# Start-up of the GNN kernel: staged zeroing of the scatter tables, a reduced set count for the first groups, and a reordered vector prologue

A Trainium2 kernel in raw Bass, reviewed for correctness before it was run.

## The reference

~~~python
import numpy as np
import jax
import jax.numpy as jnp
def _softmax(x, axis=-1):
    return jax.nn.softmax(x, axis=axis)
def _gelu(x):
    return jax.nn.gelu(x, approximate=True)
def _silu(x):
    return jax.nn.silu(x)
def _sigmoid(x):
    return jax.nn.sigmoid(x)
def _layernorm(x, axis=-1, eps=1e-05):
    m = jnp.mean(x, axis=axis, keepdims=True)
    v = jnp.var(x, axis=axis, keepdims=True)
    return (x - m) / jnp.sqrt(v + eps)
def _scatter_add(tgt, idx, src, axis=0):
    return tgt.at[idx].add(src)
def _segment_sum(src, seg, n):
    return jax.ops.segment_sum(src, seg, n)
kernel_name = 'mk_gnn_preln_d1_gnn_r8_cea355'
def setup_inputs(seed: int=0):
    np.random.seed(seed)
    _w = jnp.asarray
    def _rec_inputs():
        import jax
        import jax.numpy as jnp
        _gk = jax.random.key(seed)
        x = -0.0005121 + 1.001 * jax.random.normal(jax.random.fold_in(_gk, 1), (6250, 64), jnp.float32)
        _s = jax.random.randint(jax.random.fold_in(_gk, 2), (100000,), 0, 6250, jnp.int32)
        _d = jax.random.randint(jax.random.fold_in(_gk, 3), (100000,), 0, 6250, jnp.int32)
        _loop = jnp.arange(6250, dtype=jnp.int32)
        src = jnp.concatenate([_s, _d, _loop])
        dst = jnp.concatenate([_d, _s, _loop])
        _o = jnp.argsort(dst, stable=True)
        src = src[_o]
        dst = dst[_o]
        edge_attr_64 = 0.000189758 + 1.00013 * jax.random.normal(jax.random.fold_in(_gk, 12), (206250, 64), jnp.float32)
        return (x, src, dst, edge_attr_64)
    x, src, dst, edge_attr_64 = _rec_inputs()
    def _L0_gnn_setup():
        import jax, jax.numpy as jnp
        import numpy as np
        N_NODES = 6250
        N_EDGES = 100000
        D_NODE = 64
        D_EDGE = 64
        D_H = 128
        D_U = 32
        D_OUT = 64
        N_GRAPHS = 16
        key = jax.random.key(seed)
        ks = jax.random.split(key, 16)
        x = jax.random.normal(ks[0], (N_NODES, D_NODE), dtype=jnp.float32)
        edge_index = jax.random.randint(ks[1], (2, N_EDGES), 0, N_NODES, dtype=jnp.int64)
        edge_attr = jax.random.normal(ks[2], (N_EDGES, D_EDGE), dtype=jnp.float32)
        u = jax.random.normal(ks[3], (N_GRAPHS, D_U), dtype=jnp.float32)
        batch = jnp.sort(jax.random.randint(ks[4], (N_NODES,), 0, N_GRAPHS, dtype=jnp.int64))
        s = 0.05
        W1 = jax.random.normal(ks[5], (D_H, D_NODE + D_EDGE), dtype=jnp.float32) * s
        b1 = jax.random.normal(ks[6], (D_H,), dtype=jnp.float32) * s
        W2 = jax.random.normal(ks[7], (D_H, D_H), dtype=jnp.float32) * s
        b2 = jax.random.normal(ks[8], (D_H,), dtype=jnp.float32) * s
        Wa = jax.random.normal(ks[9], (D_H, D_NODE + D_H + D_U), dtype=jnp.float32) * s
        ba = jax.random.normal(ks[10], (D_H,), dtype=jnp.float32) * s
        Wb = jax.random.normal(ks[11], (D_OUT, D_H), dtype=jnp.float32) * s
        bb = jax.random.normal(ks[12], (D_OUT,), dtype=jnp.float32) * s
        return {'x': x, 'edge_index': edge_index, 'edge_attr': edge_attr, 'u': u, 'batch': batch, 'W1': W1, 'b1': b1, 'W2': W2, 'b2': b2, 'Wa': Wa, 'ba': ba, 'Wb': Wb, 'bb': bb}
    _L0_gnn_all = _L0_gnn_setup()
    _L0_gnn_in = {k: v for k, v in _L0_gnn_all.items() if k in ('u', 'W1', 'b1', 'W2', 'b2', 'Wa', 'ba', 'Wb', 'bb')}
    del _L0_gnn_all
    return {'x': x, 'src': src, 'dst': dst, 'edge_attr_64': edge_attr_64, 'L0_gnn_u': _L0_gnn_in['u'], 'L0_gnn_W1': _L0_gnn_in['W1'], 'L0_gnn_b1': _L0_gnn_in['b1'], 'L0_gnn_W2': _L0_gnn_in['W2'], 'L0_gnn_b2': _L0_gnn_in['b2'], 'L0_gnn_Wa': _L0_gnn_in['Wa'], 'L0_gnn_ba': _L0_gnn_in['ba'], 'L0_gnn_Wb': _L0_gnn_in['Wb'], 'L0_gnn_bb': _L0_gnn_in['bb']}
def reference(x, src, dst, edge_attr_64, L0_gnn_u, L0_gnn_W1, L0_gnn_b1, L0_gnn_W2, L0_gnn_b2, L0_gnn_Wa, L0_gnn_ba, L0_gnn_Wb, L0_gnn_bb):
    import jax
    import jax.numpy as jnp
    def _L0_gnn_ref(x, edge_index, edge_attr, u, batch, W1, b1, W2, b2, Wa, ba, Wb, bb):
        import jax, jax.numpy as jnp
        import numpy as np
        N_NODES = 6250
        N_EDGES = 100000
        D_NODE = 64
        D_EDGE = 64
        D_H = 128
        D_U = 32
        D_OUT = 64
        N_GRAPHS = 16
        row, col = (edge_index[0], edge_index[1])
        h = jnp.concatenate([x[col], edge_attr], axis=1)
        h = jax.nn.relu(h @ W1.T + b1)
        h = jax.nn.relu(h @ W2.T + b2)
        n = x.shape[0]
        summed = jax.ops.segment_sum(h, row, num_segments=n)
        cnt = jax.ops.segment_sum(jnp.ones((h.shape[0],), dtype=h.dtype), row, num_segments=n)
        agg = summed / jnp.maximum(cnt, 1.0)[:, None]
        z = jnp.concatenate([x, agg, u[batch]], axis=1)
        z = jax.nn.relu(z @ Wa.T + ba)
        return z @ Wb.T + bb
    edge_index = jnp.stack([src, dst])
    batch0 = jnp.zeros((6250,), jnp.int32)
    h = jnp.maximum(_layernorm(x, axis=-1), 0.0)
    x = x + _L0_gnn_ref(h, edge_index, edge_attr_64, L0_gnn_u, batch0, L0_gnn_W1, L0_gnn_b1, L0_gnn_W2, L0_gnn_b2, L0_gnn_Wa, L0_gnn_ba, L0_gnn_Wb, L0_gnn_bb)
    return x
_drawn_inputs = setup_inputs
def setup_inputs(seed=0):
    import zlib
    import numpy as np
    out = dict(_drawn_inputs(seed))
    spreads = {}
    factors = {'edge_attr_64': 8.0,
     'L0_gnn_W1': 7.856,
     'L0_gnn_b1': 37.884,
     'L0_gnn_W2': 3.677,
     'L0_gnn_b2': 37.737,
     'L0_gnn_ba': 8.0,
     'L0_gnn_bb': 4.922}
    for name, (base, spread) in spreads.items():
        noise = np.random.default_rng([zlib.crc32(name.encode()), seed]).standard_normal(out[name].shape)
        drawn = base * np.exp(spread * noise) if base else spread * noise
        out[name] = jnp.asarray(drawn.astype(out[name].dtype))
    for name, factor in factors.items():
        out[name] = (out[name] * factor).astype(out[name].dtype)
    return out
~~~

## The kernel before

This version passed the check below.

~~~python
import concourse.bass as bass
from concourse import mybir
from contextlib import ExitStack
N, E, D, H, DU = 6250, 206250, 64, 128, 32
P = 128
TILE = 128
TPG = 4
GE = TILE * TPG
UNROLL = 8
STEPS = -(-E // (GE * UNROLL))
NG = -(-E // GE)
NT = NG * TPG
PAIRS = -(-NG // 2)
WIN = 64
GPP = 4
RB = -(-N // (P * 4)) * 4
NROWS = P * RB
RCH = 4
NCH = RB // RCH
HALVES = [(0, 7), (7, NCH)]
C = H + 1
SCRAP = N
GRING, GLEAD = 4, 3
NACC = 4
OLAG = 8
NSETS = 4
EPS = 1e-5
assert NG <= P * GPP and N + P < NROWS and N + WIN <= NROWS
def build(nc, x, src_cols, dst_cols, src_rows, dst_rows, ea, u, w1t, b1, w2t, b2, wat, ba, wbt, bb, out):
    f32, bf16, i32 = mybir.dt.float32, mybir.dt.bfloat16, mybir.dt.int32
    ALU = mybir.AluOpType
    ACT = mybir.ActivationFunctionType
    AX = mybir.AxisListType
    ds = bass.ds
    table = nc.dram_tensor("p_table", (NROWS, H), f32, kind="Internal").ap()
    sums = nc.dram_tensor("sums", (NSETS * NROWS, C), f32, kind="Internal").ap()
    ctx = ExitStack()
    with ctx:
        def sb(name, shape, dt):
            return ctx.enter_context(nc.sbuf_tensor(name, shape, dt))
        def sem(name):
            return ctx.enter_context(nc.semaphore(name))
        x_sb = sb("x_sb", [P, RB, D], f32)
        h_sb = sb("h_sb", [P, RB, D], f32)
        o_sb = h_sb
        hT = sb("hT", [P, NCH, RCH // 2, P], f32)
        sq = sb("sq", [P, RB, D], f32)
        RW = GPP * GE
        KC = RCH * C
        regA = sb("regA", [P, max(2 * RW, 4 * 2 * GE + 4 * TPG * C + GRING * TPG * H)], f32)
        src_ri = regA[:, 0:RW].bitcast(i32).rearrange("p (b e) -> p b e", e=GE)
        src_rf = regA[:, 0:RW].rearrange("p (b e) -> p b e", e=GE)
        dst_ri = regA[:, RW:2 * RW].bitcast(i32).rearrange("p (b e) -> p b e", e=GE)
        R = regA[:, 0:4 * 2 * GE].rearrange("p (q e) -> p q e", q=UNROLL)
        o1 = 4 * 2 * GE
        scat = regA[:, o1:o1 + 4 * TPG * C].rearrange("p (s t c) -> p s t c", s=4, c=C)
        o2 = o1 + 4 * TPG * C
        X = regA[:, o2:o2 + GRING * TPG * H].rearrange("p (s t f) -> p s t f", s=GRING, f=H)
        regB = sb("regB", [P, max(RB * H, NACC * NSETS * KC)], f32)
        p_sb = regB[:, 0:RB * H].rearrange("p (r f) -> p r f", f=H)
        SA = regB[:, 0:NACC * NSETS * KC].rearrange("p (s k c) -> p s k c", s=NACC, k=NSETS)
        srcH = sb("srcH", [P, GPP, GE], bf16)
        srcL = sb("srcL", [P, GPP, GE], bf16)
        dstR = sb("dstR", [P, GPP, GE], bf16)
        far = sq.rearrange("p r f -> p (r f)")[:, 0:RW // 2].bitcast(bf16)
        srcI = sb("srcI", [P, NT], i32)
        srcF = sb("srcF", [P, NT], f32)
        home = sb("home", [P, NT], f32)
        toscrap = sb("toscrap", [P, NT], f32)
        dstI = sb("dstI", [P, NT], i32)
        base = sb("base", [1, P * GPP], i32)
        L = sb("L", [P, UNROLL, H], f32)
        S = sb("S", [P, 4, TPG, TILE], f32)
        h1 = sb("h1", [P, 2, GE], f32)
        h2 = sb("h2", [P, 2, TPG, C], f32)
        cnt = sb("cnt", [P, UNROLL, TPG], f32)
        extra = sb("extra", [P, 2, TPG], f32)
        idx = sb("idx", [P, UNROLL, TPG], i32)
        gidx = sb("gidx", [P, GRING, TPG], i32)
        zeros = sb("zeros", [P, C * 10], f32)
        ident = sb("ident", [P, P], f32)
        tri = sb("tri", [P, P], f32)
        onesf = sb("onesf", [P, P], f32)
        onesb = sb("onesb", [P, P], bf16)
        sel = sb("sel", [P, P], bf16)
        winrow = sb("winrow", [P, 1], f32)
        oh_row = sb("oh_row", [P, 1], f32)
        scrapc = sb("scrapc", [P, 1], f32)
        epsc = sb("epsc", [P, 1], f32)
        midc = sb("midc", [P, 2], f32)
        tabrow = sb("tabrow", [P, TPG], f32)
        w1x = sb("w1x", [P, 2, H], f32)
        w2 = sb("w2", [H, H], f32)
        wax = sb("wax", [P, 2, H], f32)
        waa = sb("waa", [H, H], f32)
        wau = sb("wau", [DU, H], f32)
        wb = sb("wb", [H, D], f32)
        u0 = sb("u0", [DU, 1], f32)
        b1b = sb("b1b", [P, H], f32)
        b2b = sb("b2b", [P, H], f32)
        b2w = sb("b2w", [P, 2, H], f32)
        b2p = sb("b2p", [P, 3, H], bf16)
        b2R = sb("b2R", [P, TPG, H], bf16)
        bac = sb("bac", [H, 1], f32)
        biasz = sb("biasz", [H, 1], f32)
        bbb = sb("bbb", [P, D], f32)
        stat = sb("stat", [P, 5, RB], f32)
        viol = sb("viol", [P, 6], f32)
        mode = sb("mode", [1, 1], i32)
        rc = sb("rc", [P, 2, RCH], f32)
        def take(width, at=[0]):
            at[0] += width
            return regA[:, at[0] - width:at[0]]
        s2 = take(2 * 2 * KC).rearrange("p (s k) -> p s k", s=2)
        s1 = take(KC)
        agg = take(2 * GE).rearrange("p (s r f) -> p s r f", s=2, f=H)
        aggT = take(2 * GE).rearrange("p (s e) -> p s e", s=2)
        zT = take(2 * GE).rearrange("p (s e) -> p s e", s=2)
        bank = ctx.enter_context(nc.psum_tensor("bank", [P, 8, 512], f32))
        psDst, psSrc = bank[:, 0, :], bank[:, 1, :]
        def psL1(s):
            return bank[:, 2 + s, :]
        def psL2(s):
            return bank[:, 4 + s, :]
        psSum = bank[:, 6:8, 0:2 * C]
        x_in = [sem(f"x_in{n}") for n in range(2)]
        src_rows_in = sem("src_rows_in")
        dst_rows_in = sem("dst_rows_in")
        src_cols_in = sem("src_cols_in")
        dst_cols_in = sem("dst_cols_in")
        base_in = sem("base_in")
        w1_in = sem("w1_in")
        w2_in = sem("w2_in")
        b2_in = sem("b2_in")
        wz_in = sem("wz_in")
        consts = sem("consts")
        zeroed = sem("zeroed")
        sums_zeroed = sem("sums_zeroed")
        dve_step = sem("dve_step")
        act_step = sem("act_step")
        ln_centred = sem("ln_centred")
        ln_squared = sem("ln_squared")
        ln_var = sem("ln_var")
        ln_std = sem("ln_std")
        h_ready = sem("h_ready")
        hT_psum = sem("hT_psum")
        hT_ready = sem("hT_ready")
        p_psum = sem("p_psum")
        p_ready = sem("p_ready")
        table_stored = sem("table_stored")
        far_ready = sem("far_ready")
        viol_sum = sem("viol_sum")
        mode_ready = sem("mode_ready")
        src_high = sem("src_high")
        srcL_ready = sem("srcL_ready")
        dstR_ready = sem("dstR_ready")
        srcF_ready = sem("srcF_ready")
        toscrap_ready = sem("toscrap_ready")
        home_ready = sem("home_ready")
        sel_ready = sem("sel_ready")
        b2_ready = sem("b2_ready")
        xbb_ready = sem("xbb_ready")
        zb_psum = sem("zb_psum")
        biasz_ready = sem("biasz_ready")
        ea_in = [sem(f"ea_in{q}") for q in range(4)]
        win_in = [sem(f"win_in{q}") for q in range(UNROLL)]
        bcast_done = sem("bcast_done")
        oh_ready = sem("oh_ready")
        mask_ready = sem("mask_ready")
        extra_ready = sem("extra_ready")
        idx_ready = sem("idx_ready")
        l1_done = sem("l1_done")
        h1_ready = sem("h1_ready")
        l2_done = sem("l2_done")
        h2_ready = sem("h2_ready")
        sum_done = sem("sum_done")
        scat_ready = sem("scat_ready")
        added = [sem(f"added{k}") for k in range(NSETS)]
        gidx_ready = sem("gidx_ready")
        gathered = [sem(f"gathered{s}") for s in range(GRING)]
        acc_in = [sem(f"acc_in{s}") for s in range(NACC)]
        s2_done = sem("s2_done")
        s1_done = sem("s1_done")
        agg_ready = sem("agg_ready")
        aggT_psum = sem("aggT_psum")
        aggT_ready = sem("aggT_ready")
        z_psum = sem("z_psum")
        z_ready = sem("z_ready")
        o_psum = sem("o_psum")
        o_ready = sem("o_ready")
        stored = sem("stored")
        block = ctx.enter_context(nc.Block())
        def live(i, j):
            return not isinstance(i, int) or 0 <= UNROLL * i + j < NG
        def wait(eng, s, value):
            if not isinstance(value, int) or value > 0:
                eng.wait_ge(s, value)
        def run_steps(eng, step, lead, lag):
            for j in range(-lead, UNROLL):
                step(0, j)
            with eng.Fori(1, STEPS - 1) as i:
                for j in range(UNROLL):
                    step(i, j)
            for j in range(UNROLL + lag):
                step(STEPS - 1, j)
        @block.sync
        def _(sp):
            x_v = x.rearrange("(p r) f -> p r f", p=P)
            for n, (c0, c1) in enumerate(HALVES):
                sp.dma_start(x_sb[:, RCH * c0:RCH * c1, :], x_v[:, RCH * c0:RCH * c1, :]).then_inc(x_in[n], 16)
            sp.dma_start(dst_ri, dst_rows).then_inc(dst_rows_in, 16)
            sp.dma_start(src_ri, src_rows).then_inc(src_rows_in, 16)
            sp.wait_ge(consts, 12)
            for q in range(2):
                sp.dma_start(w1x[q * D:(q + 1) * D, q, :], w1t[0:D, :]).then_inc(w1_in, 16)
            sp.dma_start(b1b[:, :], b1.partition_broadcast(P)).then_inc(w1_in, 16)
            sp.dma_start(L[0:D, :, :], w1t[D:2 * D, :].unsqueeze(1).broadcast_to([D, UNROLL, H])).then_inc(w2_in, 16)
            sp.dma_start(w2[:, :], w2t).then_inc(w2_in, 16)
            with nc.allow_non_contiguous_dma("first dst of each group"):
                sp.dma_start(base[0:1, :], dst_rows[:, :, 0:1].rearrange("(a s) b o -> a (s b o)", a=1)).then_inc(base_in, 16)
            def zero(k):
                sp.dma_start(sums[k * NROWS // 2:(k + 1) * NROWS // 2, :].rearrange("(p a b) c -> p a (b c)", p=P, b=2),
                             zeros[:, 0:2 * C].unsqueeze(1).broadcast_to([P, RB // 4, 2 * C])).then_inc(sums_zeroed, 16)
            def store_p(n):
                c0, c1 = HALVES[n]
                sp.wait_ge(p_ready, c1)
                sp.dma_start(table_v[:, RCH * c0:RCH * c1, :], p_sb[:, RCH * c0:RCH * c1, :]).then_inc(table_stored, 16)
            table_v = table.rearrange("(p r) f -> p r f", p=P)
            sp.wait_ge(zeroed, 1)
            for k in range(4):
                zero(k)
            store_p(0)
            store_p(1)
            sp.wait_ge(srcL_ready, 1)
            sp.wait_ge(dstR_ready, 1)
            sp.wait_ge(base_in, 16)
            sp.wait_ge(w2_in, 32)
            def step(i, j):
                if not live(i, j):
                    return
                g = UNROLL * i + j
                if j % 2 == 0:
                    wait(sp, l1_done, g - UNROLL + 2)
                    sp.dma_start(R[0:D, j:j + 2, :], ea[ds(4 * i + j // 2, 1)].rearrange("o f (q e) -> (o f) q e", q=2)).then_inc(ea_in[j // 2], 16)
                wait(sp, l1_done, g - UNROLL + 1)
                wait(sp, table_stored, 32)
                row = sp.value_load(base[0:1, ds(g, 1)], min_val=0, max_val=N - 1)
                sp.dma_start(L[D:P, j, :], table[ds(row, WIN), :]).then_inc(win_in[j], 16)
                if isinstance(i, int) and i == 0 and j % 2 == 1:
                    zero(4 + j // 2)
            run_steps(sp, step, 0, 0)
            for k in range(NSETS):
                sp.wait_ge(added[k], 16 * -(-(NT - k) // NSETS))
            sums_v = sums.rearrange("(k p r) c -> p k (r c)", k=NSETS, p=P)
            out_v = out.rearrange("(p r) f -> p r f", p=P)
            for c in range(NCH + OLAG):
                if c < NCH:
                    wait(sp, s2_done, c - NACC + 1)
                    sp.dma_start(SA[:, c % NACC, :, :], sums_v[:, :, c * KC:(c + 1) * KC]).then_inc(acc_in[c % NACC], 16)
                if c >= OLAG:
                    n = c - OLAG
                    sp.wait_ge(o_ready, n + 1)
                    sp.dma_start(out_v[:, RCH * n:RCH * (n + 1), :], o_sb[:, RCH * n:RCH * (n + 1), :]).then_inc(stored, 16)
            sp.wait_ge(stored, 16 * NCH)
        @block.gpsimd
        def _(pool):
            nc.gpsimd.memset(ident[:, :], 0.0).then_inc(consts, 1)
            nc.gpsimd.memset(tri[:, :], 1.0).then_inc(consts, 1)
            nc.gpsimd.memset(onesf[:, :], 1.0).then_inc(consts, 1)
            nc.gpsimd.memset(onesb[:, :], 1.0).then_inc(consts, 1)
            nc.gpsimd.memset(h2[:, :, :, H:C], 1.0).then_inc(consts, 1)
            nc.gpsimd.memset(w1x[:, :, :], 0.0).then_inc(consts, 1)
            nc.gpsimd.memset(wax[:, :, :], 0.0).then_inc(consts, 1)
            nc.gpsimd.iota(winrow[:, :], [[0, 1]], base=-D, channel_multiplier=1, allow_small_or_imprecise_dtypes=True).then_inc(consts, 1)
            nc.gpsimd.iota(scrapc[:, :], [[0, 1]], base=SCRAP, channel_multiplier=1, allow_small_or_imprecise_dtypes=True).then_inc(consts, 1)
            nc.gpsimd.iota(tabrow[:, :], [[NROWS, TPG]], base=0, channel_multiplier=0, allow_small_or_imprecise_dtypes=True).then_inc(consts, 1)
            pool.wait_ge(consts, 10)
            nc.gpsimd.affine_select(out=ident[:, :], in_=ident[:, :], compare_op=ALU.not_equal, fill=1.0, base=0,
                                    pattern=[[-1, P]], channel_multiplier=1).then_inc(consts, 1)
            nc.gpsimd.affine_select(out=tri[:, :], in_=tri[:, :], compare_op=ALU.is_ge, fill=0.0, base=0,
                                    pattern=[[-1, P]], channel_multiplier=1).then_inc(consts, 1)
            pool.wait_ge(consts, 12)
            pool.wait_ge(ln_centred, 2)
            pool.wait_ge(wz_in, 16 * 8)
            nc.gpsimd.tensor_tensor(x_sb[:, :, :], x_sb[:, :, :], bbb[:, :].unsqueeze(1).broadcast_to([P, RB, D]), ALU.add).then_inc(xbb_ready, 1)
            pool.wait_ge(src_high, 2)
            nc.gpsimd.tensor_tensor(srcL[:, :, :], src_rf, srcH[:, :, :], ALU.subtract).then_inc(srcL_ready, 1)
            pool.wait_ge(srcF_ready, 1)
            nc.gpsimd.tensor_tensor(home[:, :].rearrange("p (g t) -> p g t", t=TPG), srcF[:, :].rearrange("p (g t) -> p g t", t=TPG),
                                    tabrow[:, :].unsqueeze(1).broadcast_to([P, NG, TPG]), ALU.add).then_inc(home_ready, 1)
            pool.wait_ge(mode_ready, 1)
            pool.wait_ge(table_stored, 32)
            pool.wait_ge(sums_zeroed, 16 * 2 * NSETS)
            nought = pool.alloc_register("nought")
            bound = pool.alloc_register("bound")
            pool.wait_ge(zeroed, 1)
            pool.reg_load(nought, zeros[0:1, 0:1].bitcast(i32))
            def step(i, j, general):
                if general and live(i, j + GLEAD):
                    s = (j + GLEAD) % GRING
                    n = UNROLL * i + j + GLEAD
                    wait(pool, gathered[s], 16 * TPG * (UNROLL // GRING * i + (j + GLEAD) // GRING))
                    wait(pool, l1_done, n - GRING + 1)
                    nc.gpsimd.tensor_copy(gidx[:, s, :], dstI[:, ds(TPG * n, TPG)]).then_inc(gidx_ready, 1)
                    pool.wait_ge(gidx_ready, n + 1)
                    pool.reg_add(bound, nought, NROWS - 1)
                    for t in range(TPG):
                        nc.gpsimd.indirect_dma_start(out=X[:, s, t, :], out_offset=None, in_=table,
                                                     in_offset=bass.IndirectOffsetOnAxis(ap=gidx[:, s, t:t + 1], axis=0), bounds_check=bound).then_inc(gathered[s], 16)
                if not live(i, j) or j < 0:
                    return
                g = UNROLL * i + j
                for t in range(TPG):
                    k = (TPG * j + t) % NSETS
                    wait(pool, added[k], 16 * (UNROLL * TPG // NSETS * i + (TPG * j + t) // NSETS))
                    if t == 0:
                        pool.wait_ge(idx_ready, g + 1)
                        pool.wait_ge(scat_ready, g + 1)
                    pool.reg_add(bound, nought, NSETS * NROWS - 1)
                    nc.gpsimd.indirect_dma_start(out=sums, out_offset=bass.IndirectOffsetOnAxis(ap=idx[:, j, t:t + 1], axis=0),
                                                 in_=scat[:, j % 4, t, :], in_offset=None, bounds_check=bound,
                                                 compute_op=ALU.add).then_inc(added[k], 16)
            general = pool.value_load(mode[0:1, 0:1], min_val=0, max_val=1)
            with pool.If(general == 0):
                run_steps(pool, lambda i, j: step(i, j, False), 0, 0)
            with pool.If(general == 1):
                nc.gpsimd.dma_start(dstI[:, :], dst_cols).then_inc(dst_cols_in, 16)
                pool.wait_ge(dst_cols_in, 16)
                run_steps(pool, lambda i, j: step(i, j, True), GLEAD, 0)
            for c in range(NCH):
                s = c % NACC
                pool.wait_ge(acc_in[s], 16 * (c // NACC + 1))
                wait(pool, s1_done, c - 1)
                nc.gpsimd.tensor_tensor(s2[:, c % 2, :], SA[:, s, 0:2, :].rearrange("p k c -> p (k c)"), SA[:, s, 2:4, :].rearrange("p k c -> p (k c)"), ALU.add).then_inc(s2_done, 1)
        @block.scalar
        def _(act):
            act.dma_start(b2b[:, :], b2.partition_broadcast(P)).then_inc(b2_in, 16)
            act.dma_start(srcI[:, :], src_cols).then_inc(src_cols_in, 16)
            act.wait_ge(consts, 12)
            for q in range(2):
                act.dma_start(wax[q * D:(q + 1) * D, q, :], wat[0:D, :]).then_inc(wz_in, 16)
            act.dma_start(waa[:, :], wat[D:D + H, :]).then_inc(wz_in, 16)
            act.dma_start(wau[:, :], wat[D + H:D + H + DU, :]).then_inc(wz_in, 16)
            act.dma_start(wb[:, :], wbt).then_inc(wz_in, 16)
            with nc.allow_non_contiguous_dma("two columns of a float per partition"):
                act.dma_start(u0[:, :], u[0:1, :].rearrange("a k -> k a")).then_inc(wz_in, 16)
                act.dma_start(bac[:, :], ba.rearrange("(k a) -> k a", a=1)).then_inc(wz_in, 16)
            act.dma_start(bbb[:, :], bb.partition_broadcast(P)).then_inc(wz_in, 16)
            act.wait_ge(ln_centred, 1)
            (a0, a1), (a2, a3) = [(RCH * c0, RCH * c1) for c0, c1 in HALVES]
            nc.scalar.activation(sq[:, a0:a1, :], h_sb[:, a0:a1, :], ACT.Square).then_inc(ln_squared, 1)
            act.wait_ge(ln_centred, 2)
            nc.scalar.activation(sq[:, a2:a3, :], h_sb[:, a2:a3, :], ACT.Square).then_inc(ln_squared, 1)
            act.wait_ge(ln_var, 1)
            nc.scalar.activation(stat[:, 2, a0:a1], stat[:, 1, a0:a1], ACT.Sqrt, bias=epsc[:, :], scale=1.0 / D).then_inc(ln_std, 1)
            act.wait_ge(ln_var, 2)
            nc.scalar.activation(stat[:, 2, a2:a3], stat[:, 1, a2:a3], ACT.Sqrt, bias=epsc[:, :], scale=1.0 / D).then_inc(ln_std, 1)
            act.wait_ge(src_rows_in, 16)
            nc.scalar.activation(srcH[:, :, :], src_ri, ACT.Copy).then_inc(src_high, 1)
            act.wait_ge(src_high, 1)
            nc.scalar.activation(src_rf, src_ri, ACT.Copy).then_inc(src_high, 1)
            for c in range(NCH):
                act.wait_ge(hT_psum, c + 1)
                nc.scalar.activation(hT[:, c, :, :], bank[:, c % 2, 0:RCH // 2 * P].rearrange("p (q e) -> p q e", e=P), ACT.Copy).then_inc(hT_ready, 1)
            act.wait_ge(dstR_ready, 1)
            act.wait_ge(zeroed, 4)
            nc.scalar.activation(far, dstR[:, :, :].rearrange("p b e -> p (b e)"), ACT.Abs, bias=midc[:, 0:1]).then_inc(act_step, 1)
            act.wait_ge(act_step, 1)
            nc.scalar.activation(far, far, ACT.Relu, bias=midc[:, 1:2], accum_out=viol[:, 1:2]).then_inc(far_ready, 1)
            act.wait_ge(far_ready, 1)
            act.wait_ge(src_cols_in, 16)
            nc.scalar.activation(srcF[:, :], srcI[:, :], ACT.Copy).then_inc(srcF_ready, 1)
            act.wait_ge(srcF_ready, 1)
            act.wait_ge(consts, 12)
            nc.scalar.activation(toscrap[:, :], srcF[:, :], ACT.Identity, bias=scrapc[:, :], scale=-1.0).then_inc(toscrap_ready, 1)
            act.wait_ge(zb_psum, 1)
            nc.scalar.activation(biasz[:, :], bank[:, 6, 0:1], ACT.Identity, bias=bac[:, :]).then_inc(biasz_ready, 1)
            def step(i, j):
                if live(i, j):
                    g = UNROLL * i + j
                    act.wait_ge(l1_done, g + 1)
                    wait(act, l2_done, g - 1)
                    nc.scalar.activation(h1[:, j % 2, :], psL1(j % 2), ACT.Relu).then_inc(h1_ready, 1)
                if live(i, j - 1):
                    g = UNROLL * i + j - 1
                    act.wait_ge(l2_done, g + 1)
                    wait(act, sum_done, g - 1)
                    nc.scalar.activation(h2[:, (j - 1) % 2, :, 0:H], psL2((j - 1) % 2).rearrange("p (t f) -> p t f", t=TPG), ACT.Relu).then_inc(h2_ready, 1)
                if live(i, j - 2):
                    g = UNROLL * i + j - 2
                    act.wait_ge(sum_done, g + 1)
                    for t in range(TPG):
                        n = TPG * (j - 2 - 4) + t
                        wait(act, added[n % NSETS], 16 * (UNROLL * TPG // NSETS * i + n // NSETS + 1))
                    nc.scalar.activation(scat[:, (j - 2) % 4, :, :].rearrange("p (a t) c -> p a (t c)", a=2), psSum, ACT.Copy).then_inc(scat_ready, 1)
            run_steps(act, step, 0, 2)
            for c in range(NCH + 2):
                if c < NCH:
                    act.wait_ge(aggT_psum, c + 1)
                    if c >= 2:
                        act.wait_ge(z_psum, c - 1)
                    nc.scalar.activation(aggT[:, c % 2, :], bank[:, c % 2, :], ACT.Copy).then_inc(aggT_ready, 1)
                if 1 <= c <= NCH:
                    act.wait_ge(z_psum, c)
                    if c >= 3:
                        act.wait_ge(o_psum, c - 2)
                    nc.scalar.activation(zT[:, (c - 1) % 2, :], bank[:, 2 + (c - 1) % 2, :], ACT.Relu, bias=biasz[:, :]).then_inc(z_ready, 1)
        @block.vector
        def _(dve):
            V = nc.vector
            count = [0]
            def link(ins):
                count[0] += 1
                ins.then_inc(dve_step, 1)
                dve.wait_ge(dve_step, count[0])
            half = (WIN - 1) / 2
            V.memset(zeros[:, :], 0.0).then_inc(zeroed, 1)
            V.memset(epsc[:, :], EPS).then_inc(zeroed, 1)
            V.memset(midc[:, 0:1], -half)
            V.memset(midc[:, 1:2], -half - 0.5).then_inc(zeroed, 1)
            V.memset(viol[:, :], 0.0).then_inc(zeroed, 1)
            for n, (c0, c1) in enumerate(HALVES):
                r0, r1 = RCH * c0, RCH * c1
                dve.wait_ge(x_in[n], 16)
                link(V.tensor_reduce(stat[:, 0, r0:r1], x_sb[:, r0:r1, :], axis=AX.X, op=ALU.add))
                link(V.tensor_scalar(stat[:, 3, r0:r1], stat[:, 0, r0:r1], 1.0 / D, None, ALU.mult))
                V.tensor_tensor(h_sb[:, r0:r1, :], x_sb[:, r0:r1, :], stat[:, 3, r0:r1].unsqueeze(2).broadcast_to([P, r1 - r0, D]), ALU.subtract).then_inc(ln_centred, 1)
            for n, (c0, c1) in enumerate(HALVES):
                r0, r1 = RCH * c0, RCH * c1
                dve.wait_ge(ln_squared, n + 1)
                V.tensor_reduce(stat[:, 1, r0:r1], sq[:, r0:r1, :], axis=AX.X, op=ALU.add).then_inc(ln_var, 1)
            for n, (c0, c1) in enumerate(HALVES):
                r0, r1 = RCH * c0, RCH * c1
                dve.wait_ge(ln_std, n + 1)
                link(V.reciprocal(stat[:, 4, r0:r1], stat[:, 2, r0:r1]))
                V.scalar_tensor_tensor(out=h_sb[:, r0:r1, :], in0=h_sb[:, r0:r1, :], scalar=0.0, in1=stat[:, 4, r0:r1].unsqueeze(2).broadcast_to([P, r1 - r0, D]),
                                       op0=ALU.max, op1=ALU.mult).then_inc(h_ready, 1)
            dve.wait_ge(dst_rows_in, 16)
            V.tensor_tensor(dstR[:, :, :], dst_ri, dst_ri[:, :, 0:1].broadcast_to([P, GPP, GE]), ALU.subtract).then_inc(dstR_ready, 1)
            dve.wait_ge(consts, 12)
            dve.wait_ge(b2_in, 16)
            V.tensor_copy(sel[:, :], ident[:, :]).then_inc(sel_ready, 1)
            link(V.tensor_copy(b2p[:, 0, :], b2b[:, :]))
            link(V.tensor_tensor(b2w[:, 0, :], b2b[:, :], b2p[:, 0, :], ALU.subtract))
            link(V.tensor_copy(b2p[:, 1, :], b2w[:, 0, :]))
            link(V.tensor_tensor(b2w[:, 1, :], b2w[:, 0, :], b2p[:, 1, :], ALU.subtract))
            link(V.tensor_copy(b2p[:, 2, :], b2w[:, 1, :]))
            link(V.tensor_scalar(b2w[:, 0, :], b2p[:, 0, :], ident[:, 0:1], None, ALU.mult))
            link(V.scalar_tensor_tensor(out=b2w[:, 1, :], in0=b2p[:, 1, :], scalar=ident[:, 1:2], in1=b2w[:, 0, :], op0=ALU.mult, op1=ALU.add))
            link(V.scalar_tensor_tensor(out=b2w[:, 0, :], in0=b2p[:, 2, :], scalar=ident[:, 2:3], in1=b2w[:, 1, :], op0=ALU.mult, op1=ALU.add))
            V.tensor_copy(b2R[:, :, :], b2w[:, 0, :].unsqueeze(1).broadcast_to([P, TPG, H])).then_inc(b2_ready, 1)
            dve.wait_ge(w1_in, 48)
            for c in range(NCH):
                dve.wait_ge(p_psum, c + 1)
                V.tensor_tensor(p_sb[:, RCH * c:RCH * (c + 1), :], bank[:, 2 + c % 2, :].rearrange("p (r f) -> p r f", r=RCH),
                                b1b[:, :].unsqueeze(1).broadcast_to([P, RCH, H]), ALU.add).then_inc(p_ready, 1)
            dve.wait_ge(viol_sum, 1)
            link(V.tensor_scalar(viol[:, 2:3], bank[:, 7, 0:1], 0.0, None, ALU.is_gt))
            V.tensor_copy(mode[0:1, 0:1], viol[0:1, 2:3]).then_inc(mode_ready, 1)
            link(V.scalar_tensor_tensor(out=oh_row[:, :], in0=viol[:, 2:3], scalar=-1e6, in1=winrow[:, :], op0=ALU.mult, op1=ALU.add))
            dve.wait_ge(srcF_ready, 1)
            dve.wait_ge(toscrap_ready, 1)
            dve.wait_ge(home_ready, 1)
            def step(i, j):
                if live(i, j):
                    g = UNROLL * i + j
                    dve.wait_ge(bcast_done, g + 1)
                    wait(dve, l1_done, g - UNROLL + 1)
                    V.tensor_scalar(R[D:P, j, :], psDst[D:P, :], oh_row[D:P, :], None, ALU.is_equal).then_inc(oh_ready, 1)
                    wait(dve, sum_done, g - 3)
                    for t in range(TPG):
                        mask = V.scalar_tensor_tensor(out=S[:, j % 4, t, :], in0=psSrc[:, t * TILE:(t + 1) * TILE], scalar=srcF[:, ds(TPG * g + t, 1)],
                                                      in1=tri[:, :], op0=ALU.is_equal, op1=ALU.mult, accum_out=cnt[:, j, t:t + 1])
                    mask.then_inc(mask_ready, 1)
                if live(i, j - 1):
                    g = UNROLL * i + j - 1
                    dve.wait_ge(mask_ready, g + 1)
                    wait(dve, idx_ready, g - 1)
                    V.scalar_tensor_tensor(out=extra[:, (j - 1) % 2, :], in0=cnt[:, (j - 1) % UNROLL, :], scalar=1.5, in1=toscrap[:, ds(TPG * g, TPG)],
                                           op0=ALU.is_gt, op1=ALU.mult).then_inc(extra_ready, 1)
                if live(i, j - 2):
                    g = UNROLL * i + j - 2
                    dve.wait_ge(extra_ready, g + 1)
                    wait(dve, scat_ready, g - 3)
                    V.tensor_tensor(idx[:, (j - 2) % UNROLL, :], extra[:, (j - 2) % 2, :], home[:, ds(TPG * g, TPG)], ALU.add).then_inc(idx_ready, 1)
            run_steps(dve, step, 0, 2)
            dve.wait_ge(xbb_ready, 1)
            for c in range(NCH + 3):
                if c < NCH:
                    dve.wait_ge(s2_done, c + 1)
                    V.tensor_tensor(s1, s2[:, c % 2, 0:KC], s2[:, c % 2, KC:2 * KC], ALU.add).then_inc(s1_done, 1)
                    dve.wait_ge(s1_done, c + 1)
                    s1v = s1.rearrange("p (r c) -> p r c", r=RCH)
                    link(V.tensor_scalar(rc[:, 0, :], s1v[:, :, H], 1.0, None, ALU.max))
                    link(V.reciprocal(rc[:, 1, :], rc[:, 0, :]))
                    wait(dve, aggT_psum, c - 1)
                    V.tensor_tensor(agg[:, c % 2, :, :], s1v[:, :, 0:H], rc[:, 1, :].unsqueeze(2).broadcast_to([P, RCH, H]), ALU.mult).then_inc(agg_ready, 1)
                    dve.wait_ge(agg_ready, c + 1)
                if c >= 3:
                    n = c - 3
                    dve.wait_ge(o_psum, n + 1)
                    V.tensor_tensor(o_sb[:, RCH * n:RCH * (n + 1), :], bank[:, 4 + n % 2, 0:RCH * D].rearrange("p (r f) -> p r f", r=RCH),
                                    x_sb[:, RCH * n:RCH * (n + 1), :], ALU.add).then_inc(o_ready, 1)
        @block.tensor
        def _(pe):
            T = nc.tensor
            pe.wait_ge(consts, 12)
            pe.wait_ge(w1_in, 48)
            for c in range(NCH + 1):
                if c < NCH:
                    for n, (c0, _) in enumerate(HALVES):
                        if c == c0:
                            pe.wait_ge(h_ready, n + 1)
                    if c >= 2:
                        pe.wait_ge(hT_ready, c - 1)
                    for q in range(RCH // 2):
                        r = RCH * c + 2 * q
                        last = T.transpose(bank[:, c % 2, q * P:(q + 1) * P], h_sb[:, r:r + 2, :].rearrange("p r f -> p (r f)"), ident[:, :])
                    last.then_inc(hT_psum, 1)
                if c >= 1:
                    n = c - 1
                    pe.wait_ge(hT_ready, n + 1)
                    if n >= 2:
                        pe.wait_ge(p_ready, n - 1)
                    for q in range(RCH // 2):
                        last = T.matmul(bank[:, 2 + n % 2, 2 * q * H:2 * (q + 1) * H], hT[:, n, q, :], w1x[:, :, :].rearrange("p s f -> p (s f)"), start=True, stop=True)
                    last.then_inc(p_psum, 1)
            pe.wait_ge(far_ready, 1)
            T.matmul(bank[:, 7, 0:1], onesf[:, :], viol[:, 1:2], start=True, stop=True).then_inc(viol_sum, 1)
            pe.wait_ge(wz_in, 16 * 8)
            T.matmul(bank[:, 6, 0:1], wau[:, :], u0[:, :], start=True, stop=True).then_inc(zb_psum, 1)
            pe.wait_ge(sel_ready, 1)
            pe.wait_ge(b2_ready, 1)
            pe.wait_ge(srcL_ready, 1)
            pe.wait_ge(dstR_ready, 1)
            pe.wait_ge(w2_in, 32)
            pe.wait_ge(mode_ready, 1)
            pe.wait_ge(biasz_ready, 1)
            pe.wait_ge(p_ready, NCH)
            def step(i, j, general):
                if live(i, j) and j >= 0:
                    g = UNROLL * i + j
                    pe.wait_ge(oh_ready, g + 1)
                    pe.wait_ge(ea_in[j // 2], 16 * (i + 1))
                    pe.wait_ge(win_in[j], 16 * (i + 1))
                    wait(pe, h1_ready, g - 1)
                    if not general:
                        T.matmul(psL1(j % 2), L[:, j, :], R[:, j, :], start=True, stop=True).then_inc(l1_done, 1)
                    else:
                        T.matmul(psL1(j % 2), L[:, j, :], R[:, j, :], start=True, stop=False)
                        pe.wait_ge(gathered[j % GRING], 16 * TPG * (UNROLL // GRING * i + j // GRING + 1))
                        for t in range(TPG):
                            last = T.matmul(psL1(j % 2)[:, t * TILE:(t + 1) * TILE], X[:, j % GRING, t, :], ident[:, :], start=False, stop=t == TPG - 1)
                        last.then_inc(l1_done, 1)
                if live(i, j - 1) and j - 1 >= -1:
                    g = UNROLL * i + j - 1
                    s = (j - 1) % 2
                    pe.wait_ge(h1_ready, g + 1)
                    wait(pe, h2_ready, g - 1)
                    T.matmul(psL2(s), onesb[:, :], b2R[:, :, :].rearrange("p t f -> p (t f)"), start=True, stop=False)
                    for t in range(TPG):
                        last = T.matmul(psL2(s)[:, t * H:(t + 1) * H], h1[:, s, t * TILE:(t + 1) * TILE], w2[:, :], start=False, stop=t == TPG - 1)
                    last.then_inc(l2_done, 1)
                if live(i, j - 2):
                    g = UNROLL * i + j - 2
                    pe.wait_ge(h2_ready, g + 1)
                    pe.wait_ge(mask_ready, g + 1)
                    wait(pe, scat_ready, g)
                    for t in range(TPG):
                        last = T.matmul(bank[:, 6 + t // 2, (t % 2) * C:(t % 2 + 1) * C], S[:, (j - 2) % 4, t, :], h2[:, (j - 2) % 2, t, :], start=True, stop=True)
                    last.then_inc(sum_done, 1)
                if live(i, j + 2):
                    g = UNROLL * i + j + 2
                    b = (j + 2) % GPP
                    col = UNROLL // GPP * i + (j + 2) // GPP
                    one = sel[:, ds(col, 1)].broadcast_to([P, P])
                    wait(pe, oh_ready, g)
                    T.matmul(psDst, one, dstR[:, b, :], start=True, stop=True)
                    wait(pe, mask_ready, g)
                    T.matmul(psSrc, one, srcH[:, b, :], start=True, stop=False)
                    T.matmul(psSrc, one, srcL[:, b, :], start=False, stop=True).then_inc(bcast_done, 1)
            general = pe.value_load(mode[0:1, 0:1], min_val=0, max_val=1)
            with pe.If(general == 0):
                run_steps(pe, lambda i, j: step(i, j, False), 2, 2)
            with pe.If(general == 1):
                run_steps(pe, lambda i, j: step(i, j, True), 2, 2)
            pe.wait_ge(scat_ready, NG)
            for c in range(NCH + 2):
                if c < NCH:
                    pe.wait_ge(agg_ready, c + 1)
                    if c >= 2:
                        pe.wait_ge(aggT_ready, c - 1)
                    for r in range(RCH):
                        last = T.transpose(bank[:, c % 2, r * P:(r + 1) * P], agg[:, c % 2, r, :], ident[:, :])
                    last.then_inc(aggT_psum, 1)
                if 1 <= c <= NCH:
                    n = c - 1
                    pe.wait_ge(aggT_ready, n + 1)
                    if n >= 2:
                        pe.wait_ge(z_ready, n - 1)
                    T.matmul(bank[:, 2 + n % 2, :], waa[:, :], aggT[:, n % 2, :], start=True, stop=False)
                    for s in range(2):
                        z_half = bank[:, 2 + n % 2, :].rearrange("p (q s e) -> p q s e", q=RCH // 2, s=2)[:, :, s, :]
                        last = T.matmul(z_half, wax[:, s, :], hT[:, n, :, :], start=False, stop=s == 1)
                    last.then_inc(z_psum, 1)
                if c >= 2:
                    n = c - 2
                    pe.wait_ge(z_ready, n + 1)
                    if n >= 2:
                        pe.wait_ge(o_ready, n - 1)
                    for r in range(RCH):
                        last = T.matmul(bank[:, 4 + n % 2, r * D:(r + 1) * D], zT[:, n % 2, r * P:(r + 1) * P], wb[:, :], start=True, stop=True)
                    last.then_inc(o_psum, 1)
def kernel(x, src, dst, edge_attr_64, L0_gnn_u, L0_gnn_W1, L0_gnn_b1, L0_gnn_W2, L0_gnn_b2, L0_gnn_Wa, L0_gnn_ba, L0_gnn_Wb, L0_gnn_bb):
    import numpy as np
    import concourse.bacc as bacc
    from concourse.bass_utils import run_bass_kernel_spmd
    def pad(a, n, fill):
        a = np.asarray(a)
        return np.concatenate([a, np.full((n - a.shape[0],) + a.shape[1:], fill, a.dtype)])
    rows = P * GPP * GE
    src_p = pad(src, rows, NROWS - 1)
    dst_p = pad(dst, rows, N - 1)
    arrays = {
        "x": pad(x, NROWS, 0),
        "src_cols": np.ascontiguousarray(src_p[:NT * TILE].reshape(NT, TILE).T),
        "dst_cols": np.ascontiguousarray(dst_p[:NT * TILE].reshape(NT, TILE).T),
        "src_rows": src_p.reshape(P, GPP, GE),
        "dst_rows": dst_p.reshape(P, GPP, GE),
        "ea": np.ascontiguousarray(pad(edge_attr_64, PAIRS * 2 * GE, 0).reshape(PAIRS, 2 * GE, D).transpose(0, 2, 1)),
        "u": np.asarray(L0_gnn_u),
        "w1t": np.ascontiguousarray(np.asarray(L0_gnn_W1).T),
        "b1": np.asarray(L0_gnn_b1),
        "w2t": np.ascontiguousarray(np.asarray(L0_gnn_W2).T),
        "b2": np.asarray(L0_gnn_b2),
        "wat": np.ascontiguousarray(np.asarray(L0_gnn_Wa).T),
        "ba": np.asarray(L0_gnn_ba),
        "wbt": np.ascontiguousarray(np.asarray(L0_gnn_Wb).T),
        "bb": np.asarray(L0_gnn_bb),
    }
    nc = bacc.Bacc("TRN2", target_bir_lowering=False, num_devices=1)
    args = {}
    for name, a in arrays.items():
        args[name] = nc.dram_tensor(f"in_{name}", a.shape, mybir.dt.from_np(a.dtype), kind="ExternalInput").ap()
    out = nc.dram_tensor("out", (NROWS, D), mybir.dt.float32, kind="ExternalOutput").ap()
    build(nc, out=out, **args)
    r = run_bass_kernel_spmd(nc, [{f"in_{name}": a for name, a in arrays.items()}], core_ids=[0])
    return r.results[0]["out"][:N]
~~~

## The change

The scatter loop used to wait until all four accumulation tables in DRAM were cleared. This version lets the first two groups scatter into sets 0 and 1 only, so the loop can begin once those two are zero, while sets 2 and 3 are cleared behind it. The clearing DMAs become sixteen quarter-table transfers with one long contiguous run per partition, spread among the first window loads. The vector engine also finishes the node projection before it prepares the edge indices, so the projected table is stored earlier.

~~~diff
--- before.py
+++ after.py
@@ -23,10 +23,14 @@
 GRING, GLEAD = 4, 3
 NACC = 4
 OLAG = 8
 NSETS = 4
+EARLY = 2
+ZQ = 4
+ZFIRST = 6
+ZAFTER = (0, 2, 1, 1, 1, 1, 2, 2)
 EPS = 1e-5
-assert NG <= P * GPP and N + P < NROWS and N + WIN <= NROWS
+assert ZFIRST + sum(ZAFTER) == ZQ * NSETS and NG <= P * GPP and N + P < NROWS and N + WIN <= NROWS
 def build(nc, x, src_cols, dst_cols, src_rows, dst_rows, ea, u, w1t, b1, w2t, b2, wat, ba, wbt, bb, out):
     f32, bf16, i32 = mybir.dt.float32, mybir.dt.bfloat16, mybir.dt.int32
     ALU = mybir.AluOpType
     ACT = mybir.ActivationFunctionType
@@ -76,9 +80,9 @@
         cnt = sb("cnt", [P, UNROLL, TPG], f32)
         extra = sb("extra", [P, 2, TPG], f32)
         idx = sb("idx", [P, UNROLL, TPG], i32)
         gidx = sb("gidx", [P, GRING, TPG], i32)
-        zeros = sb("zeros", [P, C * 10], f32)
+        zeros = sb("zeros", [P, NROWS // P // ZQ * C], f32)
         ident = sb("ident", [P, P], f32)
         tri = sb("tri", [P, P], f32)
         onesf = sb("onesf", [P, P], f32)
         onesb = sb("onesb", [P, P], bf16)
@@ -87,9 +91,9 @@
         oh_row = sb("oh_row", [P, 1], f32)
         scrapc = sb("scrapc", [P, 1], f32)
         epsc = sb("epsc", [P, 1], f32)
         midc = sb("midc", [P, 2], f32)
-        tabrow = sb("tabrow", [P, TPG], f32)
+        tabrow = sb("tabrow", [P, 2, TPG], f32)
         w1x = sb("w1x", [P, 2, H], f32)
         w2 = sb("w2", [H, H], f32)
         wax = sb("wax", [P, 2, H], f32)
         waa = sb("waa", [H, H], f32)
@@ -134,9 +138,10 @@
         b2_in = sem("b2_in")
         wz_in = sem("wz_in")
         consts = sem("consts")
         zeroed = sem("zeroed")
-        sums_zeroed = sem("sums_zeroed")
+        zeroed_first = sem("zeroed_first")
+        zeroed_rest = sem("zeroed_rest")
         dve_step = sem("dve_step")
         act_step = sem("act_step")
         ln_centred = sem("ln_centred")
         ln_squared = sem("ln_squared")
@@ -209,26 +214,25 @@
             for n, (c0, c1) in enumerate(HALVES):
                 sp.dma_start(x_sb[:, RCH * c0:RCH * c1, :], x_v[:, RCH * c0:RCH * c1, :]).then_inc(x_in[n], 16)
             sp.dma_start(dst_ri, dst_rows).then_inc(dst_rows_in, 16)
             sp.dma_start(src_ri, src_rows).then_inc(src_rows_in, 16)
-            sp.wait_ge(consts, 12)
+            sp.wait_ge(consts, 13)
             for q in range(2):
                 sp.dma_start(w1x[q * D:(q + 1) * D, q, :], w1t[0:D, :]).then_inc(w1_in, 16)
             sp.dma_start(b1b[:, :], b1.partition_broadcast(P)).then_inc(w1_in, 16)
             sp.dma_start(L[0:D, :, :], w1t[D:2 * D, :].unsqueeze(1).broadcast_to([D, UNROLL, H])).then_inc(w2_in, 16)
             sp.dma_start(w2[:, :], w2t).then_inc(w2_in, 16)
             with nc.allow_non_contiguous_dma("first dst of each group"):
                 sp.dma_start(base[0:1, :], dst_rows[:, :, 0:1].rearrange("(a s) b o -> a (s b o)", a=1)).then_inc(base_in, 16)
             def zero(k):
-                sp.dma_start(sums[k * NROWS // 2:(k + 1) * NROWS // 2, :].rearrange("(p a b) c -> p a (b c)", p=P, b=2),
-                             zeros[:, 0:2 * C].unsqueeze(1).broadcast_to([P, RB // 4, 2 * C])).then_inc(sums_zeroed, 16)
+                sp.dma_start(sums[k * NROWS // ZQ:(k + 1) * NROWS // ZQ, :].rearrange("(p b) c -> p (b c)", p=P), zeros[:, :]).then_inc(zeroed_first if k < 2 * ZQ else zeroed_rest, 16)
             def store_p(n):
                 c0, c1 = HALVES[n]
                 sp.wait_ge(p_ready, c1)
                 sp.dma_start(table_v[:, RCH * c0:RCH * c1, :], p_sb[:, RCH * c0:RCH * c1, :]).then_inc(table_stored, 16)
             table_v = table.rearrange("(p r) f -> p r f", p=P)
             sp.wait_ge(zeroed, 1)
-            for k in range(4):
+            for k in range(ZFIRST):
                 zero(k)
             store_p(0)
             store_p(1)
             sp.wait_ge(srcL_ready, 1)
@@ -245,10 +249,11 @@
                 wait(sp, l1_done, g - UNROLL + 1)
                 wait(sp, table_stored, 32)
                 row = sp.value_load(base[0:1, ds(g, 1)], min_val=0, max_val=N - 1)
                 sp.dma_start(L[D:P, j, :], table[ds(row, WIN), :]).then_inc(win_in[j], 16)
-                if isinstance(i, int) and i == 0 and j % 2 == 1:
-                    zero(4 + j // 2)
+                if isinstance(i, int) and i == 0:
+                    for k in range(sum(ZAFTER[:j]), sum(ZAFTER[:j + 1])):
+                        zero(ZFIRST + k)
             run_steps(sp, step, 0, 0)
             for k in range(NSETS):
                 sp.wait_ge(added[k], 16 * -(-(NT - k) // NSETS))
             sums_v = sums.rearrange("(k p r) c -> p k (r c)", k=NSETS, p=P)
@@ -272,26 +277,28 @@
             nc.gpsimd.memset(w1x[:, :, :], 0.0).then_inc(consts, 1)
             nc.gpsimd.memset(wax[:, :, :], 0.0).then_inc(consts, 1)
             nc.gpsimd.iota(winrow[:, :], [[0, 1]], base=-D, channel_multiplier=1, allow_small_or_imprecise_dtypes=True).then_inc(consts, 1)
             nc.gpsimd.iota(scrapc[:, :], [[0, 1]], base=SCRAP, channel_multiplier=1, allow_small_or_imprecise_dtypes=True).then_inc(consts, 1)
-            nc.gpsimd.iota(tabrow[:, :], [[NROWS, TPG]], base=0, channel_multiplier=0, allow_small_or_imprecise_dtypes=True).then_inc(consts, 1)
-            pool.wait_ge(consts, 10)
+            nc.gpsimd.iota(tabrow[:, 0, :], [[0, TPG // 2], [NROWS, 2]], base=0, channel_multiplier=0, allow_small_or_imprecise_dtypes=True).then_inc(consts, 1)
+            nc.gpsimd.iota(tabrow[:, 1, :], [[NROWS, TPG]], base=0, channel_multiplier=0, allow_small_or_imprecise_dtypes=True).then_inc(consts, 1)
+            pool.wait_ge(consts, 11)
             nc.gpsimd.affine_select(out=ident[:, :], in_=ident[:, :], compare_op=ALU.not_equal, fill=1.0, base=0,
                                     pattern=[[-1, P]], channel_multiplier=1).then_inc(consts, 1)
             nc.gpsimd.affine_select(out=tri[:, :], in_=tri[:, :], compare_op=ALU.is_ge, fill=0.0, base=0,
                                     pattern=[[-1, P]], channel_multiplier=1).then_inc(consts, 1)
-            pool.wait_ge(consts, 12)
+            pool.wait_ge(consts, 13)
             pool.wait_ge(ln_centred, 2)
             pool.wait_ge(wz_in, 16 * 8)
             nc.gpsimd.tensor_tensor(x_sb[:, :, :], x_sb[:, :, :], bbb[:, :].unsqueeze(1).broadcast_to([P, RB, D]), ALU.add).then_inc(xbb_ready, 1)
             pool.wait_ge(src_high, 2)
             nc.gpsimd.tensor_tensor(srcL[:, :, :], src_rf, srcH[:, :, :], ALU.subtract).then_inc(srcL_ready, 1)
             pool.wait_ge(srcF_ready, 1)
-            nc.gpsimd.tensor_tensor(home[:, :].rearrange("p (g t) -> p g t", t=TPG), srcF[:, :].rearrange("p (g t) -> p g t", t=TPG),
-                                    tabrow[:, :].unsqueeze(1).broadcast_to([P, NG, TPG]), ALU.add).then_inc(home_ready, 1)
+            for n, (g0, g1) in enumerate([(0, EARLY), (EARLY, NG)]):
+                nc.gpsimd.tensor_tensor(home[:, g0 * TPG:g1 * TPG].rearrange("p (g t) -> p g t", t=TPG), srcF[:, g0 * TPG:g1 * TPG].rearrange("p (g t) -> p g t", t=TPG),
+                                        tabrow[:, n, :].unsqueeze(1).broadcast_to([P, g1 - g0, TPG]), ALU.add).then_inc(home_ready, 1)
             pool.wait_ge(mode_ready, 1)
             pool.wait_ge(table_stored, 32)
-            pool.wait_ge(sums_zeroed, 16 * 2 * NSETS)
+            pool.wait_ge(zeroed_first, 16 * 2 * ZQ)
             nought = pool.alloc_register("nought")
             bound = pool.alloc_register("bound")
             pool.wait_ge(zeroed, 1)
             pool.reg_load(nought, zeros[0:1, 0:1].bitcast(i32))
@@ -309,10 +316,16 @@
                                                      in_offset=bass.IndirectOffsetOnAxis(ap=gidx[:, s, t:t + 1], axis=0), bounds_check=bound).then_inc(gathered[s], 16)
                 if not live(i, j) or j < 0:
                     return
                 g = UNROLL * i + j
+                first = isinstance(i, int) and i == 0
+                if first and j == EARLY:
+                    pool.wait_ge(zeroed_rest, 16 * ZQ * (NSETS - 2))
                 for t in range(TPG):
                     k = (TPG * j + t) % NSETS
+                    if first and 2 <= TPG * j + t < TPG * EARLY + 2:
+                        n = TPG * j + t - 2
+                        pool.wait_ge(added[n % NSETS], 16 * (n // NSETS + 1))
                     wait(pool, added[k], 16 * (UNROLL * TPG // NSETS * i + (TPG * j + t) // NSETS))
                     if t == 0:
                         pool.wait_ge(idx_ready, g + 1)
                         pool.wait_ge(scat_ready, g + 1)
@@ -335,9 +348,9 @@
         @block.scalar
         def _(act):
             act.dma_start(b2b[:, :], b2.partition_broadcast(P)).then_inc(b2_in, 16)
             act.dma_start(srcI[:, :], src_cols).then_inc(src_cols_in, 16)
-            act.wait_ge(consts, 12)
+            act.wait_ge(consts, 13)
             for q in range(2):
                 act.dma_start(wax[q * D:(q + 1) * D, q, :], wat[0:D, :]).then_inc(wz_in, 16)
             act.dma_start(waa[:, :], wat[D:D + H, :]).then_inc(wz_in, 16)
             act.dma_start(wau[:, :], wat[D + H:D + H + DU, :]).then_inc(wz_in, 16)
@@ -370,9 +383,9 @@
             act.wait_ge(far_ready, 1)
             act.wait_ge(src_cols_in, 16)
             nc.scalar.activation(srcF[:, :], srcI[:, :], ACT.Copy).then_inc(srcF_ready, 1)
             act.wait_ge(srcF_ready, 1)
-            act.wait_ge(consts, 12)
+            act.wait_ge(consts, 13)
             nc.scalar.activation(toscrap[:, :], srcF[:, :], ACT.Identity, bias=scrapc[:, :], scale=-1.0).then_inc(toscrap_ready, 1)
             act.wait_ge(zb_psum, 1)
             nc.scalar.activation(biasz[:, :], bank[:, 6, 0:1], ACT.Identity, bias=bac[:, :]).then_inc(biasz_ready, 1)
             def step(i, j):
@@ -434,11 +447,16 @@
                 dve.wait_ge(ln_std, n + 1)
                 link(V.reciprocal(stat[:, 4, r0:r1], stat[:, 2, r0:r1]))
                 V.scalar_tensor_tensor(out=h_sb[:, r0:r1, :], in0=h_sb[:, r0:r1, :], scalar=0.0, in1=stat[:, 4, r0:r1].unsqueeze(2).broadcast_to([P, r1 - r0, D]),
                                        op0=ALU.max, op1=ALU.mult).then_inc(h_ready, 1)
+            dve.wait_ge(w1_in, 48)
+            for c in range(NCH):
+                dve.wait_ge(p_psum, c + 1)
+                V.tensor_tensor(p_sb[:, RCH * c:RCH * (c + 1), :], bank[:, 2 + c % 2, :].rearrange("p (r f) -> p r f", r=RCH),
+                                b1b[:, :].unsqueeze(1).broadcast_to([P, RCH, H]), ALU.add).then_inc(p_ready, 1)
             dve.wait_ge(dst_rows_in, 16)
             V.tensor_tensor(dstR[:, :, :], dst_ri, dst_ri[:, :, 0:1].broadcast_to([P, GPP, GE]), ALU.subtract).then_inc(dstR_ready, 1)
-            dve.wait_ge(consts, 12)
+            dve.wait_ge(consts, 13)
             dve.wait_ge(b2_in, 16)
             V.tensor_copy(sel[:, :], ident[:, :]).then_inc(sel_ready, 1)
             link(V.tensor_copy(b2p[:, 0, :], b2b[:, :]))
             link(V.tensor_tensor(b2w[:, 0, :], b2b[:, :], b2p[:, 0, :], ALU.subtract))
@@ -448,20 +466,15 @@
             link(V.tensor_scalar(b2w[:, 0, :], b2p[:, 0, :], ident[:, 0:1], None, ALU.mult))
             link(V.scalar_tensor_tensor(out=b2w[:, 1, :], in0=b2p[:, 1, :], scalar=ident[:, 1:2], in1=b2w[:, 0, :], op0=ALU.mult, op1=ALU.add))
             link(V.scalar_tensor_tensor(out=b2w[:, 0, :], in0=b2p[:, 2, :], scalar=ident[:, 2:3], in1=b2w[:, 1, :], op0=ALU.mult, op1=ALU.add))
             V.tensor_copy(b2R[:, :, :], b2w[:, 0, :].unsqueeze(1).broadcast_to([P, TPG, H])).then_inc(b2_ready, 1)
-            dve.wait_ge(w1_in, 48)
-            for c in range(NCH):
-                dve.wait_ge(p_psum, c + 1)
-                V.tensor_tensor(p_sb[:, RCH * c:RCH * (c + 1), :], bank[:, 2 + c % 2, :].rearrange("p (r f) -> p r f", r=RCH),
-                                b1b[:, :].unsqueeze(1).broadcast_to([P, RCH, H]), ALU.add).then_inc(p_ready, 1)
             dve.wait_ge(viol_sum, 1)
             link(V.tensor_scalar(viol[:, 2:3], bank[:, 7, 0:1], 0.0, None, ALU.is_gt))
             V.tensor_copy(mode[0:1, 0:1], viol[0:1, 2:3]).then_inc(mode_ready, 1)
             link(V.scalar_tensor_tensor(out=oh_row[:, :], in0=viol[:, 2:3], scalar=-1e6, in1=winrow[:, :], op0=ALU.mult, op1=ALU.add))
             dve.wait_ge(srcF_ready, 1)
             dve.wait_ge(toscrap_ready, 1)
-            dve.wait_ge(home_ready, 1)
+            dve.wait_ge(home_ready, 2)
             def step(i, j):
                 if live(i, j):
                     g = UNROLL * i + j
                     dve.wait_ge(bcast_done, g + 1)
@@ -503,9 +516,9 @@
                                     x_sb[:, RCH * n:RCH * (n + 1), :], ALU.add).then_inc(o_ready, 1)
         @block.tensor
         def _(pe):
             T = nc.tensor
-            pe.wait_ge(consts, 12)
+            pe.wait_ge(consts, 13)
             pe.wait_ge(w1_in, 48)
             for c in range(NCH + 1):
                 if c < NCH:
                     for n, (c0, _) in enumerate(HALVES):
~~~

## The check

The check is the build for the chip, then a run in the instruction-level simulator with its race detector on. The run must end, and the outputs must be finite and agree with the reference within bounds. The ways it can end:

A. it passes
B. a data race: two accesses to the same memory (SBUF, PSUM or DRAM) that nothing orders, a PSUM bank conflict among them
C. a semaphore race: a wait that different increments can meet, or an increment or clear that is not ordered with a wait and can change what the wait sees
D. deadlock or hang: instructions wait on each other for ever, whether the build finds the cycle, the simulator stops, or the run times out
E. NaN or inf turns up in an output or on the way
F. wrong values: finite, but they differ from the reference by more than the check allows
G. a read of memory that was never written or still holds another tile's data, or an access out of bounds
H. the build refuses the kernel: no space, an operand or instruction that the hardware rules do not allow, or a check of the builder such as low-precision accumulation
I. the chip stops the program with an error

## The review, before the run

**Zeroing coverage.** `NROWS` is 6656, so a quarter is 1664 rows, or 13 rows on each of 128 partitions. `zeros` is 13·129 = 1677 wide, and the `"(p b) c -> p (b c)"` view is also [128, 1677]. Sixteen quarters cover 26624 = 4·6656 rows. Six are issued up front. `ZAFTER` sums to 10, and its slices issue quarters 6 to 15 once each, only where `i` is the integer 0.

**Zeroing semaphores.** `k < 2 * ZQ` sends quarters 0–7 to `zeroed_first`, which totals 128. Quarters 8–15 go to `zeroed_rest`, which also totals 128. The pool waits `16 * 2 * ZQ` = 128 and `16 * ZQ * (NSETS - 2)` = 128. Both waits are for full totals, so no partial DMA count can satisfy them.

**Deadlock through the late quarters.** Quarters 6 and 7 come in SP step j=1. For g below 8, the `l1_done` thresholds on SP are at most 0, so no wait is emitted. SP needs only `consts`, `zeroed`, `p_ready`, `table_stored`, `srcL_ready`, `dstR_ready`, `base_in` and `w2_in`. The pool produces `srcL_ready` before it waits for `zeroed_first`, so no cycle exists.

**Set assignment.** The first iota yields [0, 6656, 0, 6656], so tile m of groups 0 and 1 uses set m%2. The second yields the old four offsets. `home` splits at column 8, that is 2 and 401 groups. `home_ready` reaches 2 and the vector engine waits for 2.

**Ordering of accumulates in one set.** The semaphore is still `added[m % 4]`. For m = 2..9 the pool also waits for tile m−2.
- Tile 2 waits `added[0]` ≥ 16, and tile 4 waits `added[2]` ≥ 16.
- Tile 6 waits `added[0]` ≥ 32, and tile 7 waits `added[1]` ≥ 32.
- Tile 8 returns to set 0, last used by tile 6, and waits `added[2]` ≥ 32. Tile 9 waits `added[3]` ≥ 32 for tile 7.
- Tiles 10 and 11 first touch sets 2 and 3, after `zeroed_rest` at j == 2.
- Tile 12 waits `added[0]` ≥ 48, which is tile 8.

Every such wait equals everything issued so far on that semaphore. ACT's reuse of `scat` and SP's final 16·403 per semaphore still hold, because the tile-to-semaphore map is unchanged. Both `If` branches trace the same early waits, and negative j returns first.

**Constants.** Seven memsets and four iotas give 11, and two `affine_select` give 13. All consumers (SP, pool, both in ACT, vector, PE) now wait for 13.

**Vector reorder.** The projection loop needs `w1_in` and `p_psum`. PE needs `h_ready`, `hT_ready` and `p_ready`. ACT reaches its `hT` loop without `dstR_ready`, so nothing waits on the delayed `dstR`. The raw dst indices in `regA` stay safe, because SP waits for `dstR_ready` before it loads `R`. `far` still overwrites `sq` only after `dstR_ready`. Banks 2 and 3 keep their `p_ready` handshake.

**Space.** The listed tensors add up to about 204 KB per partition. The Trainium skill's SBUF page gives about 208 KiB (212,992 bytes) usable, so the extra 1.5 KB in `zeros` fits.

**Numerics.** Only the grouping of fp32 sums changes. Offsets stay exact in fp32. Duplicate rows in a tile still go to distinct scrap rows of the tile's own set.

**Least trusted place.** Clears of sets 2 and 3 on the SP queue now overlap scatters whose destination is written as the whole `sums` tensor. The real rows are disjoint. A detector that charged an indirect DMA with its whole destination would object. The earlier version already kept scatters to different sets of `sums` in flight together and passed, which argues for row-level tracking. A smaller doubt is a two-dimensional iota pattern on a [P, 4] output; its element count matches.

Chances: A 85, B 7, C 1, D 1, E 1, F 1, G 1, H 3, I 0.

Forecast: A.

## The result

The version passed the check.

## Which parts matter

Each of these was run through the same check:

- the change without its part at lines 339 to 440 (from `act.wait_ge(consts, 12)`) of the kernel before: deadlocked ("DeadlockException: Deadlock detected! / simulate(): machine quiescent with 31 timeline(s) still parked — deadlock: /   core 0 I-1521: parked on SemWait { wait: SyncWait { sync_type: semaphore, id: 122, ant_name: Some("hT_psum"), wait_mode: sem_ge_imm, wait_value: Some(5), wait_reg: None }, receive_overhead_ns: 8 }")

## Why

The pass is the only run of the whole change, so the reasons below come from the code unless a run is named.

**Set 0 and set 1 before the first scatter.** SP issues quarters 0–5 up front and 6 and 7 in its step j=1. `zero(k)` counts quarters 0–7 on `zeroed_first`, which makes 8·16 = 128. The pool waits for `16 * 2 * ZQ` = 128, the full total. The SP steps for groups 0 and 1 need nothing from the pool beyond `consts` and `srcL_ready`, both of which the pool raises before that wait, so the two do not wait on each other. A lower threshold would let a scatter add into rows still being cleared (not run).

**Sets 2 and 3 before their first scatter.** Tiles 0–7 have offsets 0 or 6656 only, from `[[0, TPG // 2], [NROWS, 2]]`. The first tile in set 2 is tile 10, in group 2. At `first and j == EARLY` the pool waits for `zeroed_rest` at 128, its full total. A split of `home` at an earlier group than this wait would break it (not run).

**Accumulates into one set.** While two sets are in use, tile m shares its set with tile m−2, but its semaphore with tile m−4, not with m−2. The added line waits `added[n % NSETS]` for n = m−2, with m from 2 to 9. The bound `TPG * EARLY + 2` = 10 matters. Tiles 8 and 9 return to sets 0 and 1, last used by tiles 6 and 7, whose semaphores are `added[2]` and `added[3]`. A bound of 8 would leave tile 8 unordered against tile 6 (not run). From tile 12 on, the old wait covers it: tile 12 waits `added[0]` ≥ 48, which includes tile 8. Each early wait equals all that has been issued on that semaphore, so no partial count meets it.

**The moved projection loop.** The run with one part left out bears on this. That part, lines 339 to 440 of the kernel before, holds the ACT waits for 13, the vector wait for 13 and the new early projection loop. The deletion of the old loop lies after line 440 and stayed. That variant therefore has no instruction that increments `p_ready`.

The holder comes first in code order. In PE's trip c=3 the transposes of chunk 3 raise `hT_psum` to 4. The same trip then handles n=2 and stops at `pe.wait_ge(p_ready, n - 1)`, that is 1. ACT has evacuated chunks 0–3 and in trip c=4 runs `act.wait_ge(hT_psum, c + 1)`, that is 5. ACT waits for PE, and PE waits for an increment that no engine makes. The message names `hT_psum` with `wait_value: Some(5)`, as this count gives.

With the whole change, the vector engine reaches the loop after `h_ready`. PE needs `h_ready`, `hT_ready` and `p_ready`, and ACT's `hT` loop does not depend on `dstR_ready`. Delaying `dstR` therefore closes no cycle.

**What the evidence does not settle.** The deadlock shows that the loop must exist. It does not show that the early place is needed: the kernel before had it late and passed. It says nothing of the 12-to-13 waits either, since those of ACT and the vector engine left together with the loop and those of SP, the pool and PE stayed at 13. The zeroing waits, the early tile waits and the iota patterns were not left out in any run. How the detector tracks the rows of an indirect scatter into `sums` is not shown beyond the fact of the pass.

## On a chip

The Trainium skill's DMA page says that an accumulating DMA reads its destination and writes it later with nothing holding the bytes, so on a chip the result rests on the full semaphore counts that the code waits for before each reuse of a set. Whether the scatters start sooner, and how the late clears share the DMA engines with the window loads, was not measured in anything shown.

## The review in hindsight

The forecast was right. The deciding step was the tile-by-tile count, above all "Tile 8 returns to set 0, last used by tile 6, and waits `added[2]` ≥ 32", followed by tile 12 on `added[0]` ≥ 48. It covered the stretch, tiles 2 to 9, where the last user of a tile's set is on another semaphore.

The vector reorder was also read correctly. The review listed what PE and ACT need and found no wait on the delayed `dstR` in the projection handshake; SP, ACT and PE do wait for `dstR_ready` later, so its words "nothing waits" hold for that handshake alone. The left-out-part run touches the same chain: with no loop to raise `p_ready`, PE stops at n=2 and ACT at `hT_psum` 5.

The review's main doubt, that clears of sets 2 and 3 might be charged against scatters declared on all of `sums`, was answered by inference from the earlier version, which already had scatters to different sets in flight. The pass agrees with that inference but does not show how the detector works.

## What to carry to other kernels

When destinations are remapped for a start-up phase but the semaphores keep the old map, list for each item who last used its destination and on which semaphore, and carry the list past the end of the phase until the old waits cover it again. When a loop that feeds a handshake is moved, check that its increments still occur exactly once: the run that had lost the moved loop deadlocked, and the printed message names another engine's wait, for `hT_psum`, one link away from the missing `p_ready`. Where clears are staged, wait for the full DMA total of each stage, since the Trainium skill's DMA page says that an intermediate count does not tell which bytes have landed.
